# A change to a kernel

A Trainium2 kernel in raw Bass. Each change is traced through the code before it is run; then its result is given, and at the end why.

## The inputs

The reference program's inputs, by name, type and shape:

~~~text
x: float32 [8, 96, 64, 64]
L0_conv_ln1_w: float32 [96]
L0_conv_ln1_b: float32 [96]
L0_conv_in_proj_w: float32 [384, 96]
L0_conv_conv_w: float32 [192, 1, 3, 3]
L0_conv_conv_b: float32 [192]
L0_conv_x_proj_w: float32 [4, 38, 192]
L0_conv_dt_projs_w: float32 [4, 192, 6]
L0_conv_dt_projs_b: float32 [4, 192]
L0_conv_A_logs: float32 [4, 192, 16]
L0_conv_Ds: float32 [4, 192]
L0_conv_out_norm_w: float32 [192]
L0_conv_out_norm_b: float32 [192]
L0_conv_out_proj_w: float32 [96, 192]
L0_conv_skip_scale: float32 [96]
L0_conv_skip_scale2: float32 [96]
L0_conv_ln2_w: float32 [96]
L0_conv_ln2_b: float32 [96]
L0_conv_cab1_w: float32 [32, 96, 3, 3]
L0_conv_cab1_b: float32 [32]
L0_conv_cab2_w: float32 [96, 32, 3, 3]
L0_conv_cab2_b: float32 [96]
L0_conv_ca1_w: float32 [3, 96]
L0_conv_ca1_b: float32 [3]
L0_conv_ca2_w: float32 [96, 3]
L0_conv_ca2_b: float32 [96]
L1_attn_Wqkv: float32 [96, 288]
L1_attn_bqkv: float32 [288]
L1_attn_Wff: float32 [96, 96]
L1_attn_bff: float32 [96]
L1_ffn_W1: float32 [384, 96]
L1_ffn_b1: float32 [384]
L1_ffn_W2: float32 [96, 384]
L1_ffn_b2: float32 [96]
~~~

## The kernel

This version passes the check below. Parts that the changes do not touch are left out, as marked.

~~~python
from collections import namedtuple
from contextlib import ExitStack
import concourse.bass as bass
from concourse import mybir
ALU = mybir.AluOpType
ACT = mybir.ActivationFunctionType
F32 = mybir.dt.float32
BF16 = mybir.dt.bfloat16
F16 = mybir.dt.float16
FP8 = mybir.dt.float8e5
B, C, H, W = 8, 96, 64, 64
L = H * W
DI = 192
HALF = DI // 2
N = 16
R = 6
K = 4
WS = 8
XD = R + 2 * N
PT = 512
NT = L // PT
T = 1024
NC = L // T
J = 4
NS = DI * N // 128
PW = W + 2
HEADS = 6
FF = 4 * C
FT = FF // 128
EPS = 1e-5
CREDIT = 64
SEMAPHORES = """
u_made0 u_made1 u_made2 u_made3 u_stored0 u_stored1 u_stored2 u_stored3 x_loaded0 x_loaded1
x_loaded2 x_loaded3 w1_loaded centered z_silu z_stored bias1_ready w1_scaled normed squared rstd
var evacuated projected p1_zeroed log1 convolved w2_loaded pe_dt relu_made wk_loaded y_made
x_dbl_copied dbu y_stored1 y_stored0 exped reduced pe_x w2_cast scanned carried abs_made e_made
w_made ln_made delta_made du_made a_exp a_ready z_loaded0 z_loaded1 w3_loaded w3_ready acc_made
y_loaded0 y_sum13 y_loaded2 y_loaded1 y_sum02 y_loaded3 gated out_made y_normed y_centered
y_squared y_log y_var x1_made out_projected x_normed x_centered x_squared x_log x_var xl_made
cab1_done gelu_made hc_made cab2_done ca_done se_made x2_made t_normed t_centered t_squared t_log
t_var t_copied t_turned gram_added small_act small_pe small_dve t2_made attended xq_made
f_centered f_squared f_log f_var y1_made up_done h8_made o1_made down_done x_rstd y_rstd t_rstd
# ... lines 43 to 48 stand in the diff
def phase_inputs(nc, a):
    with ExitStack() as ctx:
        sb = lambda name, shape, dt=F32: ctx.enter_context(nc.sbuf_tensor(name, shape, dt))
        psum = lambda name, shape: ctx.enter_context(nc.psum_tensor(name, shape, F32))
        S = a.sems
        center, mean = sb("p1_center", [C, C]), sb("p1_mean", [C, C])
        w_in, w_in_ln = sb("p1_w_in", [C, 2 * DI]), sb("p1_w_in_ln", [C, 2 * DI])
# ... lines 56 to 63 stand in the diff
        A = sb("p1_conv", [C, 2, H, W])
# ... lines 65 to 93 stand in the diff
        @block.tensor
        def _(pe):
            pe.wait_ge(S.w1_loaded, done(NW))
            for j in range(4):
# ... lines 98 to 192 stand in the diff
            nc.vector.memset(eps[:, :], EPS).then_inc(S.p1_zeroed, 1)
# ... lines 194 to 232 stand in the diff
        psum = lambda name, shape: ctx.enter_context(nc.psum_tensor(name, shape, F32))
        S = a.sems
        BK = B * K
        a_neg, a_now = sb("a_neg", [128, K, NS]), sb("a_now", [128, NS])
        fold, eye = sb("fold", [128, 32]), sb("eye", [HALF, HALF])
        neg = sb("neg", [HALF + 1, HALF])
        w_x, w_dt, b_dt = sb("w_x", [HALF, 2, XD]), sb("w_dt", [XD, DI]), sb("b_dt", [HALF, 2])
        w_skip = sb("w_skip", [HALF, 2, HALF])
        u = sb("u", [HALF, 2, 2, T])
        xdbl = sb("xdbl", [XD, T])
        E, LG, RL = (sb(n, [HALF, T]) for n in ("E", "LG", "RL"))
        W1 = sb("W1", [HALF + 1, T])
        delta, du = LG, RL
        rep = sb("rep", [128, 2, 2, 3, T])
        BC = sb("BC", [128, 2, 2, 4, T])
        dBu = sb("dBu", [128, 4, T])
        h = sb("h", [128, 2, T])
        hC = sb("hC", [128, 6, T])
        carry = sb("carry", [128, NS])
        y = sb("y", [HALF, 2, T])
        pd = psum("pd", [128, 2, T])
        py, pp = psum("py", [128, T]), psum("pp", [128, T])
        loads = [(a_neg, a.a_log), (fold, a.fold), (eye, a.eye), (neg, a.neg)]
        NW = 16 * len(loads)
        t2 = lambda t: slice(t * PT, (t + 1) * PT)
        rep_loaded = [S.rep_loaded0, S.rep_loaded1]
        bc_loaded = [S.bc_loaded0, S.bc_loaded1, S.bc_loaded2, S.bc_loaded3]
# ... lines 260 to 265 left out
        def carries(bk, c, i):
            return (bk * (NC - 1) + c) * NS + i + 1
        def at(bk, c, i):
            return bk * NC + c + i // NS, i % NS
        block = ctx.enter_context(nc.Block())
        def chunk_loop(eng, body):
            with eng.Fori(0, BK - 1) as bk:
                for c in range(NC):
                    body(bk, c, NC)
            for c in range(NC):
                body(BK - 1, c, NC - 1 - c)
        @block.sync
        def _(sp):
            for dst, src in loads:
                sp.dma_start(dst[:], src[:]).then_inc(S.w2_loaded, 16)
            def load_weights(bk):
                sp.wait_ge(S.pe_dt, done(bk * NC * 2))
                sp.sem_inc(S.passed, 1)
                sp.wait_ge(S.relu_made, done(bk * NC * 2))
                sp.sem_inc(S.passed, 1)
                for dst, src in ((w_x, a.w_x), (w_dt, a.w_dt), (b_dt, a.b_dt)):
                    sp.dma_start(dst[:], src[bk]).then_inc(S.wk_loaded, 16)
            def load_skip(bk):
                sp.wait_ge(S.skipped, done(bk * NC * 2))
                sp.sem_inc(S.passed, 1)
                sp.dma_start(w_skip[:], a.w_skip[bk]).then_inc(S.skip_loaded, 16)
            def load_u(m, s):
                sp.wait_ge(S.skipped, done((m - 1) * 2))
                sp.sem_inc(S.passed, 1)
                sp.wait_ge(S.du_made, done((m - 1) * 2))
                sp.sem_inc(S.passed, 1)
                sp.dma_start(u[:, s, :, :], a.u_flat[m]).then_inc(u_loaded[s], 16)
            def store_bc(m, s):
                sp.wait_ge(S.x_dbl_copied, done(m + 1))
                sp.sem_inc(S.passed, 1)
                for r in range(4):
                    sp.wait_ge(bc_loaded[r], done((m - 1) * 64))
                    sp.sem_inc(S.passed, 1)
                sp.dma_start(a.bc[s], xdbl[R:XD, :]).then_inc(S.bc_stored, 16)
            def load_bc(m, s):
                sp.wait_ge(S.bc_stored, done((m + 1) * 16))
                sp.sem_inc(S.passed, 1)
                sp.wait_ge(S.dbu, done((m - 1) * NS))
                sp.sem_inc(S.passed, 1)
                sp.wait_ge(S.hc_dve, done((m - 1) * 16))
                sp.sem_inc(S.passed, 1)
                sp.wait_ge(S.hc_pool, done((m - 1) * 8))
                sp.sem_inc(S.passed, 1)
# ... lines 314 to 317 left out
            def store_prep(m, half):
                sp.wait_ge(rep_loaded[half], done(m * 64))
                sp.sem_inc(S.passed, 1)
                sp.wait_ge(S.delta_made, done(m * 2 + half + 1))
                sp.sem_inc(S.passed, 1)
                sp.dma_start(a.dd[half, 0], delta[:, :]).then_inc(S.dd_stored, 16)
                sp.wait_ge(S.du_made, done(m * 2 + half + 1))
                sp.sem_inc(S.passed, 1)
                sp.dma_start(a.dd[half, 1], du[:, :]).then_inc(S.dd_stored, 16)
            def load_rep(m, half):
                sp.wait_ge(S.dd_stored, done((m * 2 + half + 1) * 32))
                sp.sem_inc(S.passed, 1)
                sp.wait_ge(S.exped, done((m - 1) * NS + (half + 1) * NS // 2))
                sp.sem_inc(S.passed, 1)
                sp.wait_ge(S.dbu, done((m - 1) * NS + (half + 1) * NS // 2))
                sp.sem_inc(S.passed, 1)
# ... lines 334 to 336 left out
            def store_y(n, half):
                sp.wait_ge(S.y_made, done(n * 2 + half + 1))
                sp.sem_inc(S.passed, 1)
# ... lines 340 to 349 left out
            def body(bk, c, left):
                n, s = bk * NC + c, c % 2
                load_rep(n, 1)
                if left:
                    store_bc(n + 1, 1 - s)
                if c > 0:
                    store_y(n - 1, 1)
                if left:
                    load_bc(n + 1, 1 - s)
                    store_prep(n + 1, 0)
                    load_rep(n + 1, 0)
                store_y(n, 0)
                if left:
                    if left >= 2:
                        load_u(n + 2, s)
                    if c == NC - 2 and left == NC:
                        load_weights(bk + 1)
                    if c == NC - 1:
                        load_skip(bk + 1)
                    store_prep(n + 1, 1)
                if c == NC - 1:
                    store_y(n, 1)
            chunk_loop(sp, body)
            for half in range(2):
                sp.wait_ge(y_stored[half], done(16 * BK * NC))
        @block.tensor
        def _(pe):
            mm = nc.tensor.matmul
            def make_x_dbl(m, s):
                pe.wait_ge(u_loaded[s], done((m - s + 2) * 8))
                pe.wait_ge(S.wk_loaded, done((m // NC + 1) * 48))
# ... lines 381 to 397 left out
            def add_up(m, half):
                pe.wait_ge(S.relu_made, done(m * 2 + half + 1))
                pe.wait_ge(S.w_made, done(m * 2 + half + 1))
                for t in range(2):
                    mm(pp[0:HALF, t2(t)], neg[:, :], W1[:, t2(t)], start=True, stop=False)
                    mm(pp[0:HALF, t2(t)], eye[:, :], E[:, t2(t)], start=False, stop=False)
                    mm(pp[0:HALF, t2(t)], eye[:, :], RL[:, t2(t)], start=False, stop=False)
                pe.wait_ge(S.ln_made, done(m * 2 + half + 1))
                for t in range(2):
                    last = mm(pp[0:HALF, t2(t)], eye[:, :], LG[:, t2(t)], start=False, stop=True)
                last.then_inc(S.added, 1)
            def skip(n, s, half):
                if half == 0:
                    pe.wait_ge(S.skip_loaded, done((n // NC + 1) * 16))
# ... lines 412 to 433 left out
            def body(bk, c, left):
                n, s = bk * NC + c, c % 2
                for j in range(8):
                    if left and j == 0:
                        make_step(n + 1, 0)
                    if left and j == 2:
                        add_up(n + 1, 0)
                    if left and j == 6:
                        add_up(n + 1, 1)
                    if left >= 2 and j == 7:
                        make_x_dbl(n + 2, s)
                    reduce_states(n, j)
                    if j % 4 == 1:
                        skip(n, s, j // 4)
                    if left and j == 3:
                        make_step(n + 1, 1)
            chunk_loop(pe, body)
        @block.scalar
        def _(act):
            go = nc.scalar.activation
            def pick_a(bk):
                act.wait_ge(S.exped, done(bk * NC * NS))
                act.sem_inc(S.passed, 1)
                go(a_now[:, :], a_neg[:, bk % K, :], ACT.Identity).then_inc(S.a_picked, 1)
                act.wait_ge(S.a_picked, done(bk + 1))
            def expo(n, i):
# ... lines 460 to 466 left out
                go(pd[:, i % 2, :], rep[:, half, 0, g, :], ACT.Exp,
                   scale=a_now[:, i:i + 1]).then_inc(S.exped, 1)
            def save_state(bk, c, i):
                half, r, g = where(i)
                n = bk * NC + c
                if g == 2:
                    act.wait_ge(S.scanned, done(n * NS + i + 1))
                    src = h[:, i // 3 % 2, T - 1:T]
                else:
                    act.wait_ge(S.hc_dve, done((n * 8 + i // 3) * 2 + g + 1))
                    src = pd[:, i % 2, T - 1:T]
                go(carry[:, i:i + 1], src, ACT.Identity).then_inc(S.carried, 1)
                if g < 2:
                    act.wait_ge(S.carried, done(carries(bk, c, i)))
            def copy_x_dbl(m):
# ... lines 482 to 484 left out
                go(xdbl[:, :], pp[0:XD, :], ACT.Identity).then_inc(S.x_dbl_copied, 1)
            def absolute(m, half):
                act.wait_ge(S.pe_dt, done(m * 2 + half + 1))
                act.wait_ge(S.added, done(m * 2 + half))
                go(E[:, :], pp[0:HALF, :], ACT.Abs, bias=b_dt[:, half:half + 1]).then_inc(S.abs_made, 1)
            def exp_abs(m, half):
                act.wait_ge(S.abs_made, done(m * 2 + half + 1))
                go(E[:, :], E[:, :], ACT.Exp, scale=-1.0).then_inc(S.e_made, 1)
            def relu(m, half):
                act.wait_ge(S.dd_stored, done((m * 2 + half) * 32))
                go(RL[:, :], pp[0:HALF, :], ACT.Relu, bias=b_dt[:, half:half + 1]).then_inc(S.relu_made, 1)
            def one_plus(m, half):
                act.wait_ge(S.e_made, done(m * 2 + half + 1))
                go(W1[0:HALF, :], E[:, :], ACT.Identity, bias=1.0).then_inc(S.w_made, 1)
            def log(m, half):
                act.wait_ge(S.w_made, done(m * 2 + half + 1))
                act.wait_ge(S.dd_stored, done((m * 2 + half) * 32))
                go(LG[:, :], W1[0:HALF, :], ACT.Ln).then_inc(S.ln_made, 1)
            def copy_delta(m, half):
                act.wait_ge(S.added, done(m * 2 + half + 1))
                act.wait_ge(S.dd_stored, done((m * 2 + half) * 32))
                go(delta[:, :], pp[0:HALF, :], ACT.Identity).then_inc(S.delta_made, 1)
            def copy_y(n, half):
                act.wait_ge(S.reduced, done(n * 8 + half * 4 + 4))
                act.wait_ge(y_stored[half], done(n * 16))
                go(y[:, half, :], py[0:HALF, :], ACT.Identity).then_inc(S.y_made, 1)
            nc.scalar.preload_act_table_set("natural_log_exp_and_others")
            act.wait_ge(S.w2_loaded, done(NW))
            go(a_neg[:, :, :], a_neg[:, :, :], ACT.Exp).then_inc(S.a_exp, 1)
# ... lines 514 to 524 left out
            def body(bk, c, left):
                n = bk * NC + c
                for i in range(NS):
                    if c < NC - 1:
                        save_state(bk, c, i)
                    if left or i + 2 < NS:
                        if c == NC - 1 and i + 2 == NS:
                            pick_a(bk + 1)
                        expo(*at(bk, c, i + 2))
                    if i == 2 and c > 0:
                        copy_y(n - 1, 1)
                    if i == 14:
                        copy_y(n, 0)
                    if left:
                        for step, *which in AT.get(i, ()):
                            step(n + 1, *which)
                if c == NC - 1:
                    copy_y(n, 1)
            chunk_loop(act, body)
        @block.vector
        def _(dve):
            v = nc.vector
            def delta_u(m, s, half):
# ... lines 548 to 551 left out
                v.tensor_tensor(du[:, :], pp[0:HALF, :], u[:, s, half, :], ALU.mult).then_inc(S.du_made, 1)
            def scan(bk, c, i):
                half, r, g = where(i)
                n = bk * NC + c
# ... lines 556 to 559 left out
                if g == 2:
                    dve.wait_ge(S.hc_pool, done(n * 8 + i // 3 - 1))
                    if i >= 6 and c < NC - 1:
                        dve.wait_ge(S.carried, done(carries(bk, c, i - 6)))
                    dst = h[:, i // 3 % 2, :]
                else:
                    dst = pd[:, i % 2, :]
                v.tensor_tensor_scan(dst, pd[:, i % 2, :], dBu[:, i % 4, :], carry[:, i:i + 1] if c else 0.0,
                                     ALU.mult, ALU.add).then_inc(S.scanned, 1)
            def weigh(n, s, i):
# ... lines 570 to 573 left out
                v.tensor_tensor(hC[:, i % 6, :], pd[:, i % 2, :], BC[:, s, 1, r, :], ALU.mult).then_inc(S.hc_dve, 1)
            v.memset(W1[HALF:HALF + 1, :], 1.0).then_inc(S.w2_cast, 1)
            dve.wait_ge(S.a_exp, done(1))
            v.tensor_scalar(a_neg[:, :, :], a_neg[:, :, :], -1.0, None, ALU.mult).then_inc(S.a_ready, 1)
            delta_u(0, 0, 0)
            delta_u(0, 0, 1)
            def body(bk, c, left):
                n, s = bk * NC + c, c % 2
                for i in range(NS):
                    scan(bk, c, i)
                    if where(i)[2] < 2:
                        weigh(n, s, i)
                    if i == 12 and left:
                        delta_u(n + 1, 1 - s, 0)
                    if i == 23 and left:
                        delta_u(n + 1, 1 - s, 1)
            chunk_loop(dve, body)
        @block.gpsimd
        def _(pool):
            def drive(bk, c, i):
# ... lines 594 to 601 left out
                nc.gpsimd.tensor_tensor(dBu[:, i % 4, :], rep[:, half, 1, g, :], BC[:, s, 0, r, :],
                                        ALU.mult).then_inc(S.dbu, 1)
            def weigh(n, s, i):
# ... lines 605 to 607 left out
                nc.gpsimd.tensor_tensor(hC[:, i % 6, :], h[:, i // 3 % 2, :], BC[:, s, 1, r, :],
                                        ALU.mult).then_inc(S.hc_pool, 1)
            for i in range(3):
                drive(0, 0, i)
            def body(bk, c, left):
                n = bk * NC + c
                for j in range(8):
                    if not (not left and j == 7):
                        for i in range(3 * j + 3, 3 * j + 6):
                            drive(bk, c, i)
                    weigh(n, c % 2, 3 * j + 2)
            chunk_loop(pool, body)
def phase_outputs(nc, a):
    with ExitStack() as ctx:
        sb = lambda name, shape, dt=F32: ctx.enter_context(nc.sbuf_tensor("p3_" + name, shape, dt))
        S = a.sems
        center, mean = sb("center", [C, C]), sb("mean", [C, C])
# ... lines 625 to 636 left out
        eps = sb("eps", [C, 1])
# ... lines 638 to 641 left out
        ACC = sb("acc", [HALF, 2, L])
        X = sb("x", [C, L])
        XL = sb("xl", [C, PW, PW])
        G3 = sb("g3", [C, PW, W])
        hc_image = sb("hc_image", [C + 1, L])
        HC, TN = hc_image[0:C, :], hc_image
        Z = sb("z", [HALF, 2, 2, PT])
        SQ, RS, YN = sb("sq", [HALF, 2, 2 * PT]), sb("rs", [HALF, 2, PT]), sb("yn", [HALF, 2, 2, PT])
        SQ1, RS1, XN = sb("sq1", [C, 2, PT]), sb("rs1", [C, 2, PT]), sb("xn", [C, 2, PT])
# ... lines 651 to 653 left out
        XQ, Y1, H8 = sb("xq", [C, 2, PT], FP8), sb("y1", [128, FT, PT], F16), sb("h8", [128, FT, PT], FP8)
        O1 = sb("o1", [C, PT], F16)
        ps = ctx.enter_context(nc.psum_tensor("p3_ps", [128, 8, PT], F32))
        loads = [(center, a.center), (mean, a.mean), (center2, a.center2), (mean2, a.mean2), (head_mask, a.head_mask),
# ... lines 658 to 663 left out
        tile = lambda t: slice(t * PT, (t + 1) * PT)
        f_bank = (1, 7)
        z_loaded = [S.z_loaded0, S.z_loaded1]
        x_loaded, out_stored = [S.x3_loaded0, S.x3_loaded1], [S.out_stored0, S.out_stored1]
        def batch_loop(eng, body):
            with eng.Fori(0, B - 1) as b:
                body(b, True)
            body(B - 1, False)
        block = ctx.enter_context(nc.Block())
        @block.sync
        def _(sp):
            for dst, src in loads:
                sp.dma_start(dst if dst is w1_f or dst is w2_f else dst[:], src[:]).then_inc(S.w3_loaded, 16)
            sp.wait_ge(S.w3_ready, done(9))
            def load_y(b, h, k, slot, sem):
                sp.dma_start(Y[:, slot, :].rearrange("p (c t) -> p c t", c=NC),
# ... lines 680 to 689 left out
            def load_x(b, g):
                sp.wait_ge(out_stored[g], done(b * 64))
                sp.dma_start(X[:, g * 4 * PT:(g + 1) * 4 * PT], a.x[b, :, g * 4 * PT:(g + 1) * 4 * PT]) \
                  .then_inc(x_loaded[g], 16)
# ... lines 694 to 698 left out
            def body(b, more):
                if more:
                    load_y_first(b + 1, 0)
                for t in range(NT):
                    sp.wait_ge(S.gated, done(b * NT + t - 1))
                    sp.dma_start(Z[:, t % 2, :, :], a.zs[b, :, :, tile(t)]).then_inc(z_loaded[t % 2], 16)
                if more:
                    load_y_last(b + 1, 0)
                    load_y_first(b + 1, 1)
                    load_y_last(b + 1, 1)
                for g in range(2):
                    for t in range(4 * g, 4 * g + 4):
                        sp.wait_ge(S.out_made, done(b * NT + t + 1))
                        sp.dma_start(a.out[b, :, tile(t)], X[:, tile(t)]).then_inc(out_stored[g], 16)
                    if more:
                        load_x(b + 1, g)
            batch_loop(sp, body)
            for g in range(2):
                sp.wait_ge(out_stored[g], done(64 * B))
        @block.tensor
        def _(pe):
# ... lines 720 to 722 left out
            def body(b, more):
                def center_y(t):
# ... lines 725 to 727 left out
                    for out_half in range(2):
                        for in_half in range(2):
                            src = ACC[0:HALF, in_half, tile(t)].rearrange("p (w i j) -> p i w j", w=WS, i=WS)
                            last = mm(ps[0:HALF, t % 2 * 2 + out_half, :], center2[:, int(in_half != out_half), :],
                                      src, start=(in_half == 0), stop=(in_half == 1))
# ... lines 733 to 741 left out
                def project(t):
                    n = b * NT + t
                    pe.wait_ge(S.gated, done(n + 1))
                    pe.wait_ge(S.x1_made, done(n))
                    for half in range(2):
                        last = mm(ps[0:C, 5, :], w_out[:, half, :], YN[:, t % 2, half, :],
                                  start=(half == 0), stop=(half == 1))
                    last.then_inc(S.out_projected, 1)
# ... lines 750 to 755 left out
                def var_x(t):
# ... lines 757 to 759 left out
                    mm(ps[0:C, 7, :], mean[:, :], SQ1[:, t % 2, :], start=True, stop=True).then_inc(S.x_var, 1)
# ... lines 761 to 856 left out
                def var_f(t):
# ... lines 858 to 860 left out
                    mm(ps[0:C, 2, :], mean[:, :], SQ1[:, t % 2, :], start=True, stop=True).then_inc(S.f_var, 1)
                def up(t):
# ... lines 863 to 865 left out
                    pe.sem_inc(S.passed, 1)
# ... lines 867 to 869 left out
                def down(t):
# ... lines 871 to 873 left out
                    pe.sem_inc(S.passed, 1)
# ... lines 875 to 891 left out
        def _(act):
# ... lines 893 to 895 left out
            def rstd(n, bank, dst, width, log, ready):
                go(dst, ps[0:width, bank, :], ACT.Ln, bias=eps[0:width, :]).then_inc(log, 1)
                act.wait_ge(log, done(n + 1))
                go(dst, dst, ACT.Exp, scale=-0.5).then_inc(ready, 1)
            def body(b, more):
                nc.scalar.preload_act_table_set("natural_log_exp_and_others")
                for i in range(NT + 3):
                    n = b * NT + i
                    if i < NT:
                        act.wait_ge(S.y_centered, done(n + 1))
                        act.wait_ge(S.y_var, done(n - 1))
                        go(SQ[:, i % 2, :].rearrange("p (h t) -> p h t", h=2),
                           ps[0:HALF, i % 2 * 2:i % 2 * 2 + 2, :], ACT.Square).then_inc(S.y_squared, 1)
# ... lines 909 to 916 left out
                    if 2 <= i <= NT + 1:
                        act.wait_ge(S.x_centered, done(n - 1))
                        act.wait_ge(S.x_var, done(n - 3))
                        go(SQ1[:, i % 2, :], ps[0:C, 6, :], ACT.Square).then_inc(S.x_squared, 1)
                    if i >= 3:
                        act.wait_ge(S.x_normed, done(n - 2))
                        t = i - 3
                        go(XL[:, 1 + t * WS:1 + (t + 1) * WS, 1:1 + W],
                           XN[:, t % 2, :].rearrange("p (r c) -> p r c", r=WS), ACT.Identity,
                           scale=ln_w[:, :], bias=ln_b[:, :]).then_inc(S.xl_made, 1)
                for t in range(NT):
                    g, j = divmod(t, 4)
                    act.wait_ge(S.cab1_done, done(b * 2 + g + 1))
                    src = ps[32 * j:32 * j + 32, g, :].rearrange("p (r c) -> p r c", r=WS)
                    for dx in range(3):
                        lo, hi = max(0, 1 - dx), min(W, W + 1 - dx)
                        go(G3[32 * dx:32 * dx + 32, 1 + t * WS:1 + (t + 1) * WS, lo:hi],
                           src[:, :, lo + dx - 1:hi + dx - 1], ACT.Gelu,
                           bias=cab1_b[32 * j:32 * j + 32, :]).then_inc(S.gelu_made, 1)
# ... lines 936 to 940 left out
                go(hidden[:, :], ps[0:3, 4, 0:1], ACT.Relu, scale=1.0 / L, bias=ca1_b[:, :]).then_inc(S.se_made, 1)
                act.wait_ge(S.ca_done, done(b * 2 + 2))
                go(att[:, :], ps[0:C, 4, 1:2], ACT.Sigmoid, bias=ca2_b[:, :]).then_inc(S.se_made, 1)
                nc.scalar.preload_act_table_set("natural_log_exp_and_others")
                for i in range(NT + 1):
                    n = b * NT + i
                    if i < NT:
                        act.wait_ge(S.t_centered, done(n + 1))
                        act.wait_ge(S.t_var, done(n - 1))
                        go(SQ1[:, i % 2, :], ps[0:C, i % 2, :], ACT.Square).then_inc(S.t_squared, 1)
                    if i >= 1:
                        act.wait_ge(S.t_turned, done(n))
                        act.wait_ge(S.gram_added, done(n - 2))
                        go(tok[:, (i - 1) % 2, :], ps[:, 4 + (i - 1) % 2, 0:4 * (C + 1)],
                           ACT.Identity).then_inc(S.t_copied, 1)
# ... lines 956 to 960 left out
                go(gram[:, :], ps[0:C + 1, 6, 0:C + 1], ACT.Identity).then_inc(S.small_act, 1)
                act.wait_ge(S.small_pe, done(b * 4 + 1))
                go(gk[:, 0:C], ps[0:C + 1, 7, 0:C], ACT.Identity).then_inc(S.small_act, 1)
# ... lines 964 to 984 left out
        def _(dve):
# ... lines 986 to 1010 left out
            def body(b, more):
# ... lines 1012 to 1092 left out
        def _(pool):
# ... lines 1094 to 1103 left out
            def body(b, more):
                for t in range(NT):
                    n = b * NT + t
                    pool.wait_ge(S.y_scaled, done(n * 2 + 2))
                    pool.wait_ge(z_loaded[t % 2], done((b * 4 + t // 2 + 1) * 16))
                    nc.gpsimd.tensor_tensor(YN[:, t % 2], YN[:, t % 2], Z[:, t % 2], ALU.mult) \
                        .then_inc(S.gated, 1)
                if more:
                    for h in range(2):
                        add_directions(b + 1, h)
# ... lines 1114 to 1128 left out
def kernel(**inputs):
# ... lines 1130 to 1136 left out
    eye = np.eye(C, dtype=np.float32)
# ... lines 1138 to 1141 left out
    arrays = dict(
        x=f(i["x"].reshape(B, C, L)),
        center=eye - np.float32(1 / C), mean=np.full((C, C), 1 / C, np.float32),
        w_in=f(i["in_proj_w"].T), ln1_w=f(i["ln1_w"][:, None]), ln1_b=f(i["ln1_b"][:, None]),
        conv_w=f(i["conv_w"].reshape(2, HALF, 9).transpose(1, 0, 2)), conv_b=half(i["conv_b"]),
# ... lines 1147 to 1188 left out
~~~

## The check

Each version is built for the chip and then run in the instruction-level simulator with its race detector on. The run must end, and the outputs must be finite and agree with the reference within bounds. A version can fail by a data race, a semaphore race, a deadlock, NaN or inf, wrong values, a read of memory that it has not written, or a refusal by the build. The simulator fills memory that was never written with NaN and refuses most reads of bytes that still belong to an earlier tile.

## Change 1, to the kernel above

~~~diff
--- before.py
+++ after.py
@@ -43,6 +43,7 @@
 f_rstd bias_ready y_scaled xs_made o2_made y2_made passed u_loaded0 u_loaded1 skip_loaded
 bc_stored bc_loaded0 bc_loaded1 bc_loaded2 bc_loaded3 dd_stored rep_loaded0 rep_loaded1 a_picked
 skipped added hc_dve hc_pool out_stored0 out_stored1 x3_loaded0 x3_loaded1
+conv_pe
 """
 def done(count):
     return count + CREDIT
@@ -56,8 +57,9 @@
         ln_w, ln_b = sb("p1_ln_w", [C, 1]), sb("p1_ln_b", [C, 1])
         proj_bias = sb("p1_proj_bias", [C, 4])
         conv_w, conv_b = sb("p1_conv_w", [C, 2, 9]), sb("p1_conv_b", [C, 2])
+        eye, diag = sb("p1_eye", [C, C]), sb("p1_diag", [C, 2, 9, C])
         eps = sb("p1_eps", [C, 1])
-        X = sb("p1_x", [C, 4, PT])
+        X = sb("p1_x", [C, NT, PT])
         SQ, RS, XN = sb("p1_sq", [C, 2, PT]), sb("p1_rs", [C, 2, PT]), sb("p1_xn", [C, 2, PT])
         P = sb("p1_image", [C, 2, PW, PW])
         Z = sb("p1_z", [C, 2, L])
@@ -65,29 +67,61 @@
         U = sb("p1_u", [C, K, L])
         pc = psum("p1_pc", [C, 2, PT])
         pv = psum("p1_pv", [C, 2, PT])
-        po = psum("p1_po", [C, 4, PT])
+        po = psum("p1_po", [C, 2, PT])
+        pz = psum("p1_pz", [C, 2, PT])
         u_made = [S.u_made0, S.u_made1, S.u_made2, S.u_made3]
         u_stored = [S.u_stored0, S.u_stored1, S.u_stored2, S.u_stored3]
         x_loaded = [S.x_loaded0, S.x_loaded1, S.x_loaded2, S.x_loaded3]
         loads = [(center, a.center), (mean, a.mean), (w_in, a.w_in), (ln_w, a.ln1_w), (ln_b, a.ln1_b),
-                 (conv_w, a.conv_w), (conv_b, a.conv_b)]
+                 (conv_w, a.conv_w), (conv_b, a.conv_b), (eye, a.eye)]
         NW = 16 * len(loads)
+        STRIPS, TAPS, LAG = 4, 9, 5
+        ROWS = H // STRIPS
+        TILES = 2 * (STRIPS - 1)
+        STEPS = TILES // 2 * TAPS + LAG
+        OPS = TILES * TAPS
+        def strip(q):
+            return ROWS if q == 1 else ROWS * q - 1, H if q == STRIPS - 1 else ROWS * q + ROWS - 1
+        def strip_of(t):
+            return min((WS * t + WS) // ROWS, STRIPS - 1)
+        def convolved(m, tap):
+            s = m // 2 * TAPS + tap
+            if m % 2 == 0:
+                return s + 1 + max(s - LAG, 0)
+            return min(s + LAG, TILES // 2 * TAPS - 1) + 1 + s + 1
         block = ctx.enter_context(nc.Block())
+        def batch_loop(eng, body):
+            body(0, True, True)
+            with eng.Fori(1, B - 1) as b:
+                body(b, False, True)
+            body(B - 1, False, False)
         @block.sync
         def _(sp):
             for dst, src in loads:
                 sp.dma_start(dst[:], src[:]).then_inc(S.w1_loaded, 16)
-            with sp.Fori(0, B) as b:
+            def load_x(b):
                 for t in range(NT):
-                    sp.wait_ge(S.centered, done(b * NT + t + 1 - 4))
-                    sp.dma_start(X[:, t % 4, :], a.x[b, :, t * PT:(t + 1) * PT]).then_inc(x_loaded[t % 4], 16)
+                    sp.wait_ge(S.centered, done((b - 1) * NT + t + 1))
+                    sp.sem_inc(S.passed, 1)
+                    sp.dma_start(X[:, t, :], a.x[b, :, t * PT:(t + 1) * PT]).then_inc(x_loaded[t % 4], 16)
+            def store_u(b, h):
+                for k in (0, 1, 2, 3):
+                    sp.wait_ge(u_made[k], done((b * 2 + h + 1) * (NT if k < 2 else 1)))
+                    sp.sem_inc(S.passed, 1)
+                    sp.dma_start(a.u[b, k, :, :, h, :].rearrange("c p t -> p c t"),
+                                 U[:, k, :].rearrange("p (c t) -> p c t", c=NC)).then_inc(u_stored[k], 16)
+            def body(b, first, more):
+                if more:
+                    load_x(b + 1)
+                if not first:
+                    store_u(b - 1, 1)
                 sp.wait_ge(S.z_silu, done(b + 1))
+                sp.sem_inc(S.passed, 1)
                 sp.dma_start(a.zs[b], Z[:, :, :]).then_inc(S.z_stored, 16)
-                for h in range(2):
-                    for k in (0, 2, 1, 3):
-                        sp.wait_ge(u_made[k], done((b * 2 + h + 1) * (NT if k < 2 else 1)))
-                        sp.dma_start(a.u[b, k, :, :, h, :].rearrange("c p t -> p c t"),
-                                     U[:, k, :].rearrange("p (c t) -> p c t", c=NC)).then_inc(u_stored[k], 16)
+                store_u(b, 0)
+            load_x(0)
+            batch_loop(sp, body)
+            store_u(B - 1, 1)
             sp.wait_ge(S.z_stored, done(16 * B))
             for k in range(K):
                 sp.wait_ge(u_stored[k], done(16 * B * 2))
@@ -98,95 +132,142 @@
                 last = nc.tensor.matmul(po[:, 0, j:j + 1], w_in[:, j * C:(j + 1) * C], ln_b[:, :],
                                         start=True, stop=True)
             last.then_inc(S.bias1_ready, 1)
-            pe.wait_ge(S.w1_scaled, done(2))
-            with pe.Fori(0, B) as b:
-                def centre(t):
-                    n = b * NT + t
-                    pe.wait_ge(x_loaded[t % 4], done((b * 2 + t // 4 + 1) * 16))
-                    pe.wait_ge(S.normed, done(n - 1))
-                    nc.tensor.matmul(pc[:, t % 2, :], center[:, :], X[:, t % 4, :],
-                                     start=True, stop=True).then_inc(S.centered, 1)
-                def variance(t):
-                    n = b * NT + t
-                    pe.wait_ge(S.squared, done(n + 1))
-                    pe.wait_ge(S.rstd, done(n - 1))
-                    nc.tensor.matmul(pv[:, t % 2, :], mean[:, :], SQ[:, t % 2, :],
-                                     start=True, stop=True).then_inc(S.var, 1)
-                def project(t):
-                    n = b * NT + t
-                    pe.wait_ge(S.normed, done(n + 1))
-                    for j in range(4):
-                        pe.wait_ge(S.evacuated, done((n - 1) * 4 + j + 1))
-                        nc.tensor.matmul(po[:, j, :], w_in_ln[:, j * C:(j + 1) * C], XN[:, t % 2, :],
-                                         start=True, stop=True).then_inc(S.projected, 1)
-                centre(0)
+            pe.wait_ge(S.w1_scaled, done(20))
+            def centre(b, t):
+                n = b * NT + t
+                pe.wait_ge(x_loaded[t % 4], done((b * 2 + t // 4 + 1) * 16))
+                pe.wait_ge(S.normed, done(n - 1))
+                nc.tensor.matmul(pc[:, t % 2, :], center[:, :], X[:, t, :],
+                                 start=True, stop=True).then_inc(S.centered, 1)
+            def variance(b, t):
+                n = b * NT + t
+                pe.wait_ge(S.squared, done(n + 1))
+                pe.wait_ge(S.rstd, done(n - 1))
+                nc.tensor.matmul(pv[:, t % 2, :], mean[:, :], SQ[:, t % 2, :],
+                                 start=True, stop=True).then_inc(S.var, 1)
+            def project(b, t):
+                n = b * NT + t
+                pe.wait_ge(S.normed, done(n + 1))
+                for j in range(4):
+                    pe.wait_ge(S.evacuated, done(n * 4 + j - 1))
+                    nc.tensor.matmul(po[:, j % 2, :], w_in_ln[:, j * C:(j + 1) * C], XN[:, t % 2, :],
+                                     start=True, stop=True).then_inc(S.projected, 1)
+            def convolve(b, h):
+                pe.wait_ge(S.evacuated, done((b * NT + 2) * 4 + h + 1))
+                for k in range(2):
+                    pe.wait_ge(u_made[k], done((b * 2 + h - 1) * NT + 2))
+                for tap in range(TAPS):
+                    for t in range(2):
+                        top = t * WS + tap // 3
+                        op = nc.tensor.matmul(pz[:, t, :], diag[:, h, tap, :],
+                                              P[:, h, top:top + WS, tap % 3:tap % 3 + W],
+                                              start=(tap == 0), stop=(tap == TAPS - 1))
+                        if tap == TAPS - 1:
+                            op.then_inc(S.conv_pe, 1)
+            def norm(b, with_convolution):
+                centre(b, 0)
                 for t in range(NT):
                     if t + 1 < NT:
-                        centre(t + 1)
-                    variance(t)
+                        centre(b, t + 1)
+                    if t == 0 and with_convolution:
+                        convolve(b - 1, 1)
+                    variance(b, t)
                     if t > 0:
-                        project(t - 1)
-                project(NT - 1)
+                        project(b, t - 1)
+                project(b, NT - 1)
+            def body(b, first, more):
+                convolve(b, 0)
+                if more:
+                    norm(b + 1, True)
+                else:
+                    convolve(b, 1)
+            norm(0, False)
+            batch_loop(pe, body)
         @block.scalar
         def _(act):
             act.wait_ge(S.bias1_ready, done(1))
             nc.scalar.copy(proj_bias[:, :], po[:, 0, 0:4]).then_inc(S.w1_scaled, 1)
             act.wait_ge(S.w1_scaled, done(2))
             act.wait_ge(S.p1_zeroed, done(2))
-            with act.Fori(0, B) as b:
+            def square(b, t):
+                n = b * NT + t
+                act.wait_ge(S.centered, done(n + 1))
+                act.wait_ge(S.var, done(n - 1))
+                nc.scalar.activation(SQ[:, t % 2, :], pc[:, t % 2, :], ACT.Square).then_inc(S.squared, 1)
+            def rstd(b, t):
+                n = b * NT + t
+                act.wait_ge(S.var, done(n + 1))
+                act.wait_ge(S.normed, done(n - 1))
+                nc.scalar.activation(RS[:, t % 2, :], pv[:, t % 2, :], ACT.Ln,
+                                     bias=eps[:, :]).then_inc(S.log1, 1)
+                act.wait_ge(S.log1, done(n + 1))
+                nc.scalar.activation(RS[:, t % 2, :], RS[:, t % 2, :], ACT.Exp,
+                                     scale=-0.5).then_inc(S.rstd, 1)
+            def evacuate(b, t):
+                n = b * NT + t
+                for j in range(4):
+                    if j == 1:
+                        q = strip_of(t) if t > 0 else 0
+                        if q == 0:
+                            act.wait_ge(S.conv_pe, done(b * 4))
+                        else:
+                            act.wait_ge(S.convolved, done((b - 1) * OPS + convolved(2 + q, TAPS - 1)))
+                    act.wait_ge(S.projected, done(n * 4 + j + 1))
+                    if j < 2:
+                        dst = P[:, j, 1 + t * WS:1 + (t + 1) * WS, 1:1 + W]
+                        src = po[:, j % 2, :].rearrange("p (r c) -> p r c", r=WS)
+                    else:
+                        dst, src = Z[:, j - 2, t * PT:(t + 1) * PT], po[:, j % 2, :]
+                    nc.scalar.activation(dst, src, ACT.Identity,
+                                         bias=proj_bias[:, j:j + 1]).then_inc(S.evacuated, 1)
+            def norm(b):
                 nc.scalar.preload_act_table_set("natural_log_exp_and_others")
-                def square(t):
-                    n = b * NT + t
-                    act.wait_ge(S.centered, done(n + 1))
-                    act.wait_ge(S.var, done(n - 1))
-                    nc.scalar.activation(SQ[:, t % 2, :], pc[:, t % 2, :], ACT.Square).then_inc(S.squared, 1)
-                def rstd(t):
-                    n = b * NT + t
-                    act.wait_ge(S.var, done(n + 1))
-                    act.wait_ge(S.normed, done(n - 1))
-                    nc.scalar.activation(RS[:, t % 2, :], pv[:, t % 2, :], ACT.Ln,
-                                         bias=eps[:, :]).then_inc(S.log1, 1)
-                    act.wait_ge(S.log1, done(n + 1))
-                    nc.scalar.activation(RS[:, t % 2, :], RS[:, t % 2, :], ACT.Exp,
-                                         scale=-0.5).then_inc(S.rstd, 1)
-                def evacuate(t):
-                    n = b * NT + t
-                    for j in range(4):
-                        act.wait_ge(S.projected, done(n * 4 + j + 1))
-                        if j < 2:
-                            dst = P[:, j, 1 + t * WS:1 + (t + 1) * WS, 1:1 + W]
-                            src = po[:, j, :].rearrange("p (r c) -> p r c", r=WS)
-                        else:
-                            dst, src = Z[:, j - 2, t * PT:(t + 1) * PT], po[:, j, :]
-                        nc.scalar.activation(dst, src, ACT.Identity,
-                                             bias=proj_bias[:, j:j + 1]).then_inc(S.evacuated, 1)
-                square(0)
+                act.wait_ge(S.z_stored, done(b * 16))
+                square(b, 0)
                 for t in range(NT):
                     if t + 1 < NT:
-                        square(t + 1)
-                    rstd(t)
-                    if t == 1:
-                        act.wait_ge(S.convolved, done(b * NT * 18))
-                        act.wait_ge(S.z_stored, done(b * 16))
+                        square(b, t + 1)
+                    rstd(b, t)
                     if t > 0:
-                        evacuate(t - 1)
-                evacuate(NT - 1)
+                        evacuate(b, t - 1)
+                evacuate(b, NT - 1)
+            def silu_z(b):
                 act.wait_ge(S.evacuated, done((b + 1) * NT * 4))
                 nc.scalar.activation(Z[:, :, :], Z[:, :, :], ACT.Silu).then_inc(S.z_silu, 1)
-                for h in range(2):
-                    act.wait_ge(S.convolved, done((b + 1) * NT * 18 - 1 + h))
-                    for k in range(2):
-                        act.wait_ge(u_stored[k], done((b * 2 + h) * 16))
-                        act.wait_ge(u_made[k + 2], done(b * 2 + h))
-                        for t in range(NT):
-                            rows = A[:, h, t * WS:(t + 1) * WS, :]
-                            if k == 0:
-                                dst = U[:, 0, t * PT:(t + 1) * PT].rearrange("p (w i j) -> p i w j", w=WS, i=WS)
-                                src = rows.rearrange("p i (w j) -> p i w j", j=WS)
-                            else:
-                                dst = U[:, 1, :].rearrange("p (w g j i) -> p g w j i", w=WS, g=WS, j=WS)[:, t]
-                                src = rows.rearrange("p i (w j) -> p w j i", j=WS)
-                            nc.scalar.activation(dst, src, ACT.Silu, bias=conv_b[:, h:h + 1]).then_inc(u_made[k], 1)
+            def silu_u(b, h, k, t):
+                if t == 0:
+                    act.wait_ge(u_stored[k], done((b * 2 + h) * 16))
+                    act.wait_ge(u_made[k + 2], done(b * 2 + h))
+                if t < 2:
+                    act.wait_ge(S.conv_pe, done((b * 2 + h) * 2 + t + 1))
+                    rows = pz[:, t, :].rearrange("p (i w) -> p i w", i=WS)
+                else:
+                    act.wait_ge(S.convolved, done(b * OPS + convolved(3 * h + strip_of(t) - 1, TAPS - 1)))
+                    rows = A[:, h, t * WS:(t + 1) * WS, :]
+                if k == 0:
+                    dst = U[:, 0, t * PT:(t + 1) * PT].rearrange("p (w i j) -> p i w j", w=WS, i=WS)
+                    src = rows.rearrange("p i (w j) -> p i w j", j=WS)
+                else:
+                    dst = U[:, 1, :].rearrange("p (w g j i) -> p g w j i", w=WS, g=WS, j=WS)[:, t]
+                    src = rows.rearrange("p i (w j) -> p w j i", j=WS)
+                nc.scalar.activation(dst, src, ACT.Silu, bias=conv_b[:, h:h + 1]).then_inc(u_made[k], 1)
+            def silu_half(b, h):
+                for k in range(2):
+                    for t in range(2):
+                        silu_u(b, h, k, t)
+                for k in range(2):
+                    for t in range(2, NT):
+                        silu_u(b, h, k, t)
+            def body(b, first, more):
+                silu_half(b, 0)
+                if more:
+                    norm(b + 1)
+                silu_half(b, 1)
+                if more:
+                    silu_z(b + 1)
+            norm(0)
+            silu_z(0)
+            batch_loop(act, body)
         @block.vector
         def _(dve):
             nc.vector.memset(P[:, :, :, :], 0.0).then_inc(S.p1_zeroed, 1)
@@ -194,39 +275,53 @@
             dve.wait_ge(S.w1_loaded, done(NW))
             nc.vector.tensor_scalar(w_in_ln[:, :], w_in[:, :], ln_w[:, 0:1], None,
                                     ALU.mult).then_inc(S.w1_scaled, 1)
-            with dve.Fori(0, B) as b:
-                def normalise(t):
-                    n = b * NT + t
-                    dve.wait_ge(S.rstd, done(n + 1))
-                    dve.wait_ge(S.projected, done((n - 1) * 4))
-                    nc.vector.tensor_tensor(XN[:, t % 2, :], pc[:, t % 2, :], RS[:, t % 2, :],
-                                            ALU.mult).then_inc(S.normed, 1)
-                def convolve(t):
-                    top, end = max(WS * t - 1, 0), H if t == NT - 1 else WS * t + WS - 1
-                    dve.wait_ge(S.evacuated, done((b * NT + t + 1) * 4))
-                    if t == 0:
-                        dve.wait_ge(S.u_made0, done(b * 2 * NT))
-                        dve.wait_ge(S.u_made1, done(b * 2 * NT))
-                    for tap in range(9):
-                        for h in range(2):
-                            src = P[:, h, top + tap // 3:end + tap // 3, tap % 3:tap % 3 + W]
-                            if tap == 0:
-                                op = nc.vector.tensor_scalar(A[:, h, top:end], src, conv_w[:, h, 0:1], None, ALU.mult)
-                            else:
-                                dve.wait_ge(S.convolved, done((b * NT + t) * 18 + tap * 2 + h - 1))
-                                op = nc.vector.scalar_tensor_tensor(A[:, h, top:end], src, conv_w[:, h, tap:tap + 1],
-                                                                    A[:, h, top:end], ALU.mult, ALU.add)
-                            op.then_inc(S.convolved, 1)
-                for t in range(NT):
-                    normalise(t)
-                    if t > 0:
-                        convolve(t - 1)
-                convolve(NT - 1)
-                for h in range(2):
+            for h in range(2):
+                for tap in range(TAPS):
+                    nc.vector.tensor_scalar(diag[:, h, tap, :], eye[:, :], conv_w[:, h, tap:tap + 1], None,
+                                            ALU.mult).then_inc(S.w1_scaled, 1)
+            def normalise(b, t):
+                n = b * NT + t
+                dve.wait_ge(S.rstd, done(n + 1))
+                dve.wait_ge(S.projected, done((n - 1) * 4))
+                nc.vector.tensor_tensor(XN[:, t % 2, :], pc[:, t % 2, :], RS[:, t % 2, :],
+                                        ALU.mult).then_inc(S.normed, 1)
+            def convolve(b, m, tap):
+                h, q = m // 3, m % 3 + 1
+                top, end = strip(q)
+                src = P[:, h, top + tap // 3:end + tap // 3, tap % 3:tap % 3 + W]
+                if tap == 0:
+                    dve.wait_ge(S.evacuated, done((b * NT + 2 * q + 1) * 4 + h + 1))
                     for k in range(2):
-                        dve.wait_ge(u_made[k], done((b * 2 + h + 1) * NT))
-                        dve.wait_ge(u_stored[k + 2], done((b * 2 + h) * 16))
-                        nc.vector.tensor_copy(U[:, k + 2, :], U[:, k, ::-1]).then_inc(u_made[k + 2], 1)
+                        dve.wait_ge(u_made[k], done((b * 2 + h - 2) * NT + 2 * q + 2))
+                    op = nc.vector.tensor_scalar(A[:, h, top:end], src, conv_w[:, h, 0:1], None, ALU.mult)
+                else:
+                    dve.wait_ge(S.convolved, done(b * OPS + convolved(m, tap - 1)))
+                    op = nc.vector.scalar_tensor_tensor(A[:, h, top:end], src, conv_w[:, h, tap:tap + 1],
+                                                        A[:, h, top:end], ALU.mult, ALU.add)
+                op.then_inc(S.convolved, 1)
+            def reverse(b, h, k):
+                dve.wait_ge(u_made[k], done((b * 2 + h + 1) * NT))
+                dve.wait_ge(u_stored[k + 2], done((b * 2 + h) * 16))
+                nc.vector.tensor_copy(U[:, k + 2, :], U[:, k, ::-1]).then_inc(u_made[k + 2], 1)
+            def body(b, first, more):
+                for s in range(STEPS):
+                    if s < STEPS - LAG:
+                        convolve(b, s // TAPS * 2, s % TAPS)
+                    if s >= LAG:
+                        convolve(b, (s - LAG) // TAPS * 2 + 1, (s - LAG) % TAPS)
+                    if s in (1, 3, 5, 7):
+                        normalise(b, 4 + s // 2)
+                    if s in (11, 13) and not first:
+                        reverse(b - 1, 1, (s - 11) // 2)
+                    if s in (21, 23):
+                        reverse(b, 0, (s - 21) // 2)
+                    if s in (24, 26, 28, 30) and more:
+                        normalise(b + 1, (s - 24) // 2)
+            for t in range(4):
+                normalise(0, t)
+            batch_loop(dve, body)
+            for k in range(2):
+                reverse(B - 1, 1, k)
 def phase_scan(nc, a):
     with ExitStack() as ctx:
         sb = lambda name, shape, dt=F32: ctx.enter_context(nc.sbuf_tensor(name, shape, dt))
~~~

### Trace

1. Hunks in order.
 - Semaphore `conv_pe` is added.
 - SBUF: `eye` and `diag` [C,2,9,C] are new, and `X` grows from 4 to `NT` = 8 slots. PSUM: `po` goes from 4 to 2 banks and `pz` of 2 banks is new.
 - `loads` gains `a.eye`. Strip constants and `batch_loop` are added.
 - SP: `load_x` runs a batch ahead into slot `t`, with `x_loaded[t % 4]` kept. `store_u` lags.
 - PE: it waits `w1_scaled` at 20, and gains `convolve` into `pz`.
 - ACT: `evacuate` gets new waits, and SiLU reads `pz` for t<2 and `A` otherwise.
 - DVE: 18 `diag` writes also increment `w1_scaled`. Strip convolutions, normalisations and reversals are interleaved.

2. Space. Per partition in bytes: three 384-byte matrices 1152, two w_in 3072, `diag` 6912, `X` 16384, SQ/RS/XN 12288, `P` 34848, `Z` 32768, `A` 32768, `U` 65536, small ones about 120. The total is about 205850 against about 212,800, so roughly 7 KiB is free. PSUM is 2+2+2+2 = 8 banks of 2 KiB, exactly full. The new bias matmuls use `po[:, 0, 0:4]`, still inside.

3. New operands. `eye` is 96x96 (`np.eye(C)`, HALF = C = 96). The `diag` matmul takes fp32 SBUF operands, a moving pattern of 8x64 = 512 columns, and one bank of output. Two groups alternate between banks 0 and 1 of `pz`, each started at tap 0; the Trainium skill's PSUM page puts the clearing of written bits per bank, so neither disturbs the other. Legal.

4. Convolution counting. STEPS = 27+5 = 32 and OPS = 54. `convolved(0,0)` = 1. `convolved(1,0)`: s=0, min(5,26)+1+0+1 = 7; DVE has done evens 0..5 (6 ops) and the first odd one, so 7. `convolved(5,8)`: s=26, 27+27 = 54. The formula matches the issue order. Strip 1 is rows 16..30, strip 2 is 31..46, strip 3 is 47..63. PE covers rows 0..15. All 64 rows are made.

5. Does `evacuate` overwrite `P` still being read? Tile 1 holds rows 8..15, and row 15 is read by strip 1; `strip_of(1)` = 16//16 = 1, so it waits `convolved(3,8)`. Tile 0 waits `conv_pe` at 4b, all PE convolutions of earlier batches. For half 0, ACT's preceding `silu_half(b,0)` already waited for both kinds. Closed by those waits.

6. `A` and `pz` reuse. Strip q=2 of half h waits u_made (2b+h-2)*8+6, tiles 0..5 of the same half one batch earlier, covering rows 31..46. `pz` waits u_made (2b+h-1)*8+2 for both k, which are the two tiles that read it. Within `silu_half` t=0,1 come first for each k, so the counts hold.

7. Deadlock, middle batch. DVE body b+1, s=0 waits for tile 3's first half of `evacuated`. That needs ACT `rstd(4)` and PE `project(3)`, which need normalised tiles 0..3, made at s=24..30 of body b. At s=5, strip 2 waits for tile 5; ACT must pass `square(7)`, whose `centre(7)` needs `normed` of six tiles, and tile 5 was normalised at s=3. SP sends z of batch b+1 only after `store_u(b,1)`, made at s=11,13 of body b+1; ACT reaches `silu_half(b,1)` after `norm(b+1)`, whose last normalise is at s=7. At the end, `body(B-1)` skips the next batch everywhere. No cycle found.

8. `X` loading. Old: the load of t waited `centered` at b*8+t+1-4, so t=4 could not start until tile 0 had been loaded and consumed; each `x_loaded` semaphore had one DMA in flight. New:
 `sp.wait_ge(S.centered, done((b - 1) * NT + t + 1))`.
 For b=0, t=0 this is 64-7 = 57 and for t=4 it is 61. With the credit of 64 (that start value is set in omitted lines, but the passing code's negative counts rely on it) both pass at once. SP therefore issues tiles 0 and 4 back to back, both incrementing `x_loaded0`.

9. Can PE's first wait be met by the wrong load? `pe.wait_ge(x_loaded[t % 4], done((b * 2 + t // 4 + 1) * 16))` with b=0, t=0 asks for 16. Two DMAs bring 32 in all, and sixteen may be a mix of both. The Trainium skill's DMA page says that completion is not FIFO per issuing engine and that two in-flight DMAs sharing a semaphore let a wait pass before the earlier one landed. No other wait stands between the loads of t=0 and t=4. In later batches, load t=4 waits only for `centered` of the previous batch's tile 4, which also says nothing of load t=0 of the new batch. So the wait is ambiguous, and the read of `X[:, 0, :]` with it.

10. `w1_scaled`. Old: one increment from ACT's copy of `proj_bias`, one from DVE; ACT's `done(2)` needed both. Now DVE makes 1+18 increments with no wait between them beyond `w1_loaded`. ACT still has
 `act.wait_ge(S.w1_scaled, done(2))`.
 DVE's `w_in_ln` and first `diag` alone reach 2, before ACT's own copy completes. Is data harmed? `evacuate` reads `proj_bias` after `projected`, and PE issued `project` after `done(20)`, which needs all 20 increments, the copy included. The data stay ordered, yet the wait itself can be met by different increments.

11. Remaining waits. `u_stored[k]` still has one store in flight: each new one waits for `u_made`, whose maker waited for the earlier store. `w1_loaded` is awaited at its full total. `conv_pe` is incremented by PE only, which completes in order.

12. Weighing. Space, counts, reuse and progress hold, and no wrong arithmetic is visible. Two waits can be satisfied by different increments: `w1_scaled` at 2 during set-up, on two unordered engines, and `x_loaded0` at 16, with two loads in flight from the first batch. Both are present on every run. The second could also show as a race on `X`, but the ambiguous wait is the thing met first. The forecast is a semaphore race.

Verdict before the run: it fails with a semaphore race (chance of passing: 12 in 100).

### Result

The version failed with a semaphore race.

~~~text
SemaphoreRace: Activation (I-1151) waits for semaphore $117 w1_scaled >= 66, which can be met by DVE (I-1976) (incremented it to 65), DVE (I-1977) (incremented it to 66) and also by DVE (I-1976) (incremented it to 65), DVE (I-1977) (incremented it to 66), DVE (I-1978) (incremented it to 67), DVE (I-1979) (incremented it to 68), DVE (I-1980) (incremented it to 69), DVE (I-1981) (incremented it to 70), DVE (I-1982) (incremented it to 71), DVE (I-1983) (incremented it to 72), DVE (I-1984) (incremented it to 73), DVE (I-1985) (incremented it to 74), DVE (I-1986) (incremented it to 76), DVE (I-1987) (incremented it to 77), DVE (I-1988) (incremented it to 78): on hardware the wait may pass after either.
~~~

## Trying a fix

Step 10 names it: DVE I-1976 and I-1977 lift `w1_scaled` from credit 64 to 66, ACT's `done(2)`. Its total is 20, so ACT must wait for 20. Step 9's slip on `x_loaded` also needs mending: one DMA per semaphore per batch, two tiles each.

~~~diff
--- before.py
+++ after.py
@@ -101,8 +101,10 @@
                 sp.dma_start(dst[:], src[:]).then_inc(S.w1_loaded, 16)
             def load_x(b):
-                for t in range(NT):
-                    sp.wait_ge(S.centered, done((b - 1) * NT + t + 1))
+                for p in range(NT // 2):
+                    sp.wait_ge(S.centered, done((b - 1) * NT + 2 * p + 2))
                     sp.sem_inc(S.passed, 1)
-                    sp.dma_start(X[:, t, :], a.x[b, :, t * PT:(t + 1) * PT]).then_inc(x_loaded[t % 4], 16)
+                    sp.dma_start(X[:, 2 * p:2 * p + 2, :],
+                                 a.x[b, :, 2 * p * PT:(2 * p + 2) * PT].rearrange("c (t w) -> c t w", t=2)) \
+                      .then_inc(x_loaded[p], 16)
             def store_u(b, h):
                 for k in (0, 1, 2, 3):
@@ -136,5 +138,5 @@
             def centre(b, t):
                 n = b * NT + t
-                pe.wait_ge(x_loaded[t % 4], done((b * 2 + t // 4 + 1) * 16))
+                pe.wait_ge(x_loaded[t // 2], done((b + 1) * 16))
                 pe.wait_ge(S.normed, done(n - 1))
                 nc.tensor.matmul(pc[:, t % 2, :], center[:, :], X[:, t, :],
@@ -188,5 +190,5 @@
             act.wait_ge(S.bias1_ready, done(1))
             nc.scalar.copy(proj_bias[:, :], po[:, 0, 0:4]).then_inc(S.w1_scaled, 1)
-            act.wait_ge(S.w1_scaled, done(2))
+            act.wait_ge(S.w1_scaled, done(20))
             act.wait_ge(S.p1_zeroed, done(2))
             def square(b, t):
~~~

A wait for 20 takes every increment of `w1_scaled`; DVE needs nothing from ACT before them, so no cycle arises. Each `x_loaded` now gains 16 per batch, and its next DMA follows `centered` of the pair's second tile, which followed PE's wait. Batch 0 asks at most 64, the credit. Space and the semaphore count stay. The rearranged source is a new form, and a race in the long interleaving could still have been hidden, but the recounted waits hold. Chance of passing: 77 in 100.

The patched version passed the check.

The run confirms that both waits now pass the check and that the rearranged load builds and agrees with the reference (the patched version was not run on a chip); no run tested either hunk alone. The patch cures both ambiguities. For `w1_scaled` it mends no data hazard, since the data were ordered already. ACT's first `square` followed all 18 `diag` writes before the patch as well, because it waits for `centered`, which PE raises only after its own `done(20)`. The merged load does add dependences: `centre` of tile 0, for example, now needs tile 1 loaded too.

## Why change 1 failed

The message reports a wait that different sets of increments can meet. An increment that the wait did not count is safe when it is ordered after the wait, or after the increments that the wait counted. When DVE's first two increments meet `done(2)`, the increment of ACT's own copy is ordered after neither. In the earlier passing kernel `w1_scaled` received two increments in all, one from ACT's copy into `proj_bias` and one from DVE's `w_in_ln`, so `done(2)` required both.

For this wait only the checker objects, as the code settles: `evacuate` reads `proj_bias` after `projected`, PE projects only after its own `done(20)`, and `eps` is covered by `p1_zeroed`.

The shared `x_loaded` was a separate hazard, which the old wait on `centered` for the tile four back prevented. The Trainium skill's DMA page says that a wait can pass on a shared semaphore before the earlier transfer has landed, so a chip could read stale `X` (not run).

The trace in hindsight. Step 10 decided the case: it found the wait that the message names, and it also showed that the data stay ordered. Step 12 named two ambiguous waits and expected a semaphore race, without saying which of them is reported first.

The second fault, in steps 8 and 9, is real by the code: thresholds 57 and 61 pass at once, so two loads share `x_loaded0`. The same holds for `x_loaded1` to `x_loaded3`, so the count of two ambiguous waits in step 12 is too low. The patched version lacks it, because each `x_loaded` has one load in flight and PE waits `done((b + 1) * 16)`. The failing run says nothing of it.

Step 2 slips in calling the bias matmuls into `po` new, since the diff prints them unchanged. Step 8 took the credit's start value from left-out lines, and the message's values agree with it. The pass of the patched version bears out the space, counts, reuse and progress of steps 2 to 7 in the simulator.

To carry over. When a change adds increments to an existing semaphore, recheck each wait on it in every engine: it is safe when it asks for the new total, or when every increment that it does not count is ordered after the wait or after those that it counts. When loads run further ahead, check that no semaphore has two DMAs in flight unless each wait on it asks for all of them, or those that it does not ask for are ordered after the wait or after those that it counts.
